# A change to a kernel

A Trainium2 kernel in Tile for eight cores. Each change is traced through the code before it is run; then its result is given, and at the end why.

## The inputs

From the reference program:

~~~python
kernel_name = 'mk_decoder_preln_d1_seqx_r4_fae1e5'
~~~

The reference program's inputs, by name, type and shape, before any split over the cores:

~~~text
x: bfloat16 [2, 1024, 256]
ctx_768: bfloat16 [2, 154, 192]
L0_attn_Wq: bfloat16 [256, 256]
L0_attn_bq: bfloat16 [256]
L0_attn_Wk: bfloat16 [256, 256]
L0_attn_bk: bfloat16 [256]
L0_attn_Wv: bfloat16 [256, 256]
L0_attn_bv: bfloat16 [256]
L0_attn_Wo: bfloat16 [256, 256]
L0_attn_bo: bfloat16 [256]
L0_xattn_w_q: bfloat16 [256, 1024]
L0_xattn_w_k: bfloat16 [192, 1024]
L0_xattn_w_v: bfloat16 [192, 1024]
L0_xattn_w_o: bfloat16 [1024, 256]
L0_xattn_b_o: bfloat16 [256]
L0_ffn_w_router: bfloat16 [16, 256]
L0_ffn_gate_up_proj: bfloat16 [16, 256, 1024]
L0_ffn_down_proj: bfloat16 [16, 512, 256]
L0_ffn_w_gate: bfloat16 [512, 256]
L0_ffn_w_up: bfloat16 [512, 256]
L0_ffn_w_down: bfloat16 [256, 512]
~~~

## The kernel

This version passes the check below.

~~~python
import concourse.bass as bass
import concourse.tile as tile
from concourse import mybir
from concourse.libnrt import PhysicalAddress, logical_to_physical_core_id
from concourse.kernels.custom_comms.operand import get_peer_info
ACT = mybir.ActivationFunctionType
ALU = mybir.AluOpType
AX = mybir.AxisListType
F32, F16, BF = mybir.dt.float32, mybir.dt.float16, mybir.dt.bfloat16
C = 64
def input_shard_spec():
    return {"x": ("core_a", None, None), "ctx_768": ("core_a", None, None)}
def kernel(tc, ins, outs):
    nc = tc.nc
    from contextlib import ExitStack
    with ExitStack() as es:
        body(nc, tc, ins, outs[0], es)
def body(nc, tc, ins, out, es):
    V, S, G, T, SP = nc.vector, nc.scalar, nc.gpsimd, nc.tensor, nc.sync
    cst = es.enter_context(tc.sbuf_pool(name="cst", bufs=1))
    wk = es.enter_context(tc.sbuf_pool(name="wk", bufs=2))
    ps = es.enter_context(tc.psum_pool(name="ps", bufs=2))
    front_cm = tc.sbuf_pool(name="front", bufs=1)
    front = front_cm.__enter__()
    NE_ = 9
    n_ = [0]
    def sb(shape, dt, name):
        return cst.tile(shape, dt, name=name)
    def fr(shape, dt, name):
        return front.tile(shape, dt, name=name)
    def tmp(shape, dt, tag, bufs=2):
        n_[0] += 1
        return wk.tile(shape, dt, name=f"{tag}_{n_[0]}", tag=tag, bufs=bufs)
    def ftmp(shape, dt, tag, bufs=2):
        n_[0] += 1
        return front.tile(shape, dt, name=f"{tag}_{n_[0]}", tag=tag, bufs=bufs)
    def psS(shape=(128, 1024), dt=F32):
        n_[0] += 1
        return ps.tile(list(shape), dt, name=f"S{n_[0]}", tag="S", bufs=2)
    def psM(shape=(128, 512), dt=F32):
        n_[0] += 1
        return ps.tile(list(shape), dt, name=f"M{n_[0]}", tag="M", bufs=2)
    def psA(shape=(128, 512), dt=F32):
        n_[0] += 1
        return ps.tile(list(shape), dt, name=f"A{n_[0]}", tag="A", bufs=2)
    x = ins["x"][0]
    x_all = fr([128, 8, 256], BF, "x_all")
    xq = fr([128, 2, 256], BF, "xq")
    xqv = x.rearrange("(t p j) d -> j p t d", p=128, j=4)
    def load_x(i, n):
        SP.dma_start(out=x_all[:, i:i + n, :], in_=x[128 * i:128 * (i + n)].rearrange("(t p) d -> p t d", p=128))
    jv = S.partition_id() % 4
    load_x(0, 1)
    S.dma_start(out=xq[:, 0, :], in_=xqv[bass.ds(jv, 1), :, 0, :].rearrange("a p d -> (a p) d"))
    load_x(1, 2)
    load_x(3, 1)
    S.dma_start(out=xq[:, 1, :], in_=xqv[bass.ds(jv, 1), :, 1, :].rearrange("a p d -> (a p) d"))
    def loadw(name, rows, cols, nm, eng=None, al=None):
        k = rows // 128
        w = (al or sb)([128, k, cols], BF, nm)
        (eng or SP).dma_start(out=w[:], in_=ins[name].rearrange("(k p) n -> p k n", p=128))
        return w
    Wk_ = loadw("L0_attn_Wk", 256, 256, "Wk_", S, al=fr)
    Wq_ = loadw("L0_attn_Wq", 256, 256, "Wq_", S, al=fr)
    bq = fr([128, 2], BF, "bq")
    SP.dma_start(out=bq[:], in_=ins["L0_attn_bq"].rearrange("(t p) -> p t", p=128), allow_slow_non_contiguous=True)
    bv = fr([128, 2], BF, "bv")
    SP.dma_start(out=bv[:], in_=ins["L0_attn_bv"].rearrange("(t p) -> p t", p=128), allow_slow_non_contiguous=True)
    ctx = ins["ctx_768"][0]
    cx0 = fr([128, 192], BF, "cx0")
    cx1 = fr([128, 192], BF, "cx1")
    SP.dma_start(out=cx0[:], in_=ctx[0:128, :])
    SP.dma_start(out=cx1[0:26, :], in_=ctx[128:154, :])
    wk2 = fr([128, 2, 1024], BF, "wk2")
    wv2 = fr([128, 2, 1024], BF, "wv2")
    def load_w2(w, nm):
        SP.dma_start(out=w[:, 0, :], in_=ins[nm][0:128, :])
        SP.dma_start(out=w[0:64, 1, :], in_=ins[nm][128:192, :])
    load_w2(wk2, "L0_xattn_w_k")
    load_x(4, 2)
    load_x(6, 2)
    Wv_ = loadw("L0_attn_Wv", 256, 256, "Wv_", S, al=fr)
    load_w2(wv2, "L0_xattn_w_v")
    def ones_select(shape, dt, name, sels):
        t = sb(shape, dt, name)
        G.memset(t[:], 1.0)
        for pat, base, cm, op in sels:
            G.affine_select(out=t[:], in_=t[:], pattern=pat, compare_op=op, fill=0.0, base=base, channel_multiplier=cm)
        return t
    idh = ones_select([128, 128], F16, "idh", [([[1, 128]], 0, -1, ALU.is_equal)])
    mhalf = sb([128, 2], F32, "mhalf")
    G.memset(mhalf[:], -0.5)
    dum = sb([128, 1], F32, "dum")
    S.activation(dum[:], mhalf[:, 0:1], ACT.Exp)
    idb = ones_select([128, 128], BF, "idb", [([[1, 128]], 0, -1, ALU.is_equal)])
    hm = ones_select([128, 8, 32], F16, "hm", [([[-16, 8], [0, 32]], 0, 1, ALU.is_ge),
                                               ([[16, 8], [0, 32]], 15, -1, ALU.is_ge)])
    wide = sb([128, 33, 4], BF, "wide")
    G.memset(wide[:], 1.0)
    G.affine_select(out=wide[:], in_=wide[:], pattern=[[4, 33], [1, 4]], compare_op=ALU.is_ge, fill=0.0,
                    base=0, channel_multiplier=-1)
    for w in (wk2, wv2):
        G.memset(w[64:128, 1, :], 0.0)
    def ln_stats(xt, mv, dep=None):
        st = tmp([128, 6], F32, "st")
        i = V.bn_stats(out=st[:], in_=xt)
        if dep is not None:
            after(i, dep)
        V.bn_aggr(out=mv, in_=st[:])
    def rstd_of(var, n, tag):
        r = tmp([128, n], F32, tag + "r", 4)
        v = tmp([128, n], F32, tag + "v", 4)
        V.tensor_scalar(out=v[:], in0=var, scalar1=1e-5, scalar2=None, op0=ALU.add)
        G.tensor_tensor(out=r[:], in0=v[:], in1=mhalf[:, 0:n], op=ALU.pow)
        return r
    KZ = sb([128, 8, 2, 128], F16, "KZ")
    KRf = sb([128, 1280], F16, "KRf")
    KR = KRf[:, 0:1024].rearrange("p (g a n) -> p g a n", g=4, a=2)
    V2 = sb([128, 16, 65], F16, "V2")
    VR = sb([128, 4, 4, 65], F16, "VR")
    def prep_ctx():
        cT = fr([128, 2, 154], BF, "cT")
        G.memset(cT[64:128, 1, :], 0.0)
        pt = psM([128, 2, 256], BF)
        T.transpose(pt[:, 0, 0:128], cx0[:, 0:128], idb[:])
        T.transpose(pt[0:64, 1, 0:128], cx0[:, 128:192], idb[:])
        T.transpose(pt[:, 0, 128:154], cx1[0:26, 0:128], idb[0:26, 0:26])
        T.transpose(pt[0:64, 1, 128:154], cx1[0:26, 128:192], idb[0:26, 0:26])
        V.tensor_copy(cT[:, 0, :], pt[:, 0, 0:154])
        V.tensor_copy(cT[0:64, 1, :], pt[0:64, 1, 0:154])
        cT4 = fr([128, 2, 4, 32], BF, "cT4")
        G.memset(cT4[:], 0.0)
        for i in range(4):
            G.tensor_copy(cT4[:, :, i, 0:26], cT[:, :, 128:154])
        yield
        G.memset(KZ[:], 0.0)
        G.memset(KRf[:], 0.0)
        for g in range(4):
            pk = psM([128, 2, 256])
            for mm in range(2):
                m = 2 * g + mm
                for k in range(2):
                    mi = T.matmul(pk[:, mm, 0:154], lhsT=wk2[:, k, 128 * m:128 * m + 128], rhs=cT[:, k, :], start=k == 0, stop=k == 1)
                    after(mi, tr1)
            ks = ftmp([128, 2, 154], F16, "ks")
            V.tensor_copy(ks[:], pk[:, :, 0:154])
            for e in range(2):
                rows = slice(64 * e, 64 * e + 64)
                G.tensor_copy(KZ[rows, 2 * g:2 * g + 2, e, :], ks[rows, :, 0:128])
                b = 256 * g + 32 * e
                G.tensor_copy(KRf[rows, b:b + 384].rearrange("p (a n) -> p a n", a=2)[:, :, 0:26], ks[rows, :, 128:154])
            yield
        G.memset(VR[:], 0.0)
        G.memset(V2[:, :, 64:65], 1.0)
        for i in range(4):
            G.memset(VR[32 * i:32 * i + 26, :, i, 64:65], 1.0)
        for c in range(2):
            cs = slice(512 * c, 512 * c + 512)
            pv1 = psM([128, 512])
            for k in range(2):
                T.matmul(pv1[:], lhsT=cT[:, k, 0:128], rhs=wv2[:, k, cs], start=k == 0, stop=k == 1)
            V.tensor_copy(V2[:, 8 * c:8 * c + 8, 0:64], pv1[:].rearrange("p (h d) -> p h d", d=64))
            yield
            pv2 = psM([128, 512])
            for k in range(2):
                T.matmul(pv2[:], lhsT=cT4[:, k].rearrange("p a b -> p (a b)"), rhs=wv2[:, k, cs], start=k == 0, stop=k == 1)
            for i in range(4):
                rows = slice(32 * i, 32 * i + 32)
                V.tensor_copy(VR[rows, 2 * c:2 * c + 2, i, 0:64],
                              pv2[rows, :].rearrange("p (g i d) -> p g i d", g=2, i=4)[:, :, i, :])
            yield
    xnT = fr([128, 2, 1024], F16, "xnT")
    xqT = fr([128, 2, 256], F16, "xqT")
    KT = fr([128, 2, 1024], F16, "KT")
    QB = fr([128, 2, 8, 256], F16, "QB")
    Va = fr([128, 8, 16, 17], F16, "Va")
    bqf = sb([128, 2], F32, "bqf")
    def after(inst, dep):
        tc.add_manual_dep(inst.ins, dep.ins.name, mybir.DependencyInfo(
            mybir.DependencyClass.NoSync, mybir.DependencyReason.DATA), reason="order")
    def xt_of(i):
        return x_all[:, i, :] if i < 8 else xq[:, i - 8, :]
    def front_stats(grp, dep=None):
        m = tmp([128, 2, 2], F32, "mv", 5)
        for a, i in enumerate(grp):
            ln_stats(xt_of(i), m[:, a, :], dep)
        return m, rstd_of(m[:, :, 1], 2, "ln1")
    def front_xT(grp, mr, psf, cp):
        m, r = mr
        for a, i in enumerate(grp):
            xn = ftmp([128, 256], F16, "xn", 4)
            last = V.tensor_scalar(out=xn[:], in0=xt_of(i), scalar1=m[:, a, 0:1], scalar2=r[:, a:a + 1],
                                   op0=ALU.subtract, op1=ALU.mult)
            pt = psf([128, 2, 128], F16)
            for k in range(2):
                lastT = T.transpose(pt[:, k, :], xn[:, 128 * k:128 * k + 128], idh[:])
            cp(xnT[:, :, 128 * i:128 * i + 128] if i < 8 else xqT[:, :, 128 * (i - 8):128 * (i - 7)], pt[:])
        return last, lastT
    def kproj(i, n, psf):
        pk = psf([128, 2, 128 * n])
        for t in range(2):
            for k in range(2):
                T.matmul(pk[:, t, :], lhsT=Wk_[:, k, 128 * t:128 * t + 128], rhs=xnT[:, k, 128 * i:128 * (i + n)],
                         start=k == 0, stop=k == 1)
        V.tensor_copy(KT[:, :, 128 * i:128 * (i + n)], pk[:])
    def qproj(qt, psf):
        pq = psf([128, 2, 128])
        qT = ftmp([128, 2, 128], F16, "qT")
        for t in range(2):
            for k in range(2):
                T.matmul(pq[:, t, :], lhsT=Wq_[:, k, 128 * t:128 * t + 128], rhs=xqT[:, k, 128 * qt:128 * qt + 128],
                         start=k == 0, stop=k == 1)
            S.activation(qT[:, t, :], pq[:, t, :], ACT.Identity, bias=bqf[:, t:t + 1])
        for t in range(2):
            V.tensor_tensor(out=QB[:, t, :, 128 * qt:128 * qt + 128].rearrange("p i (a b) -> p i a b", b=32),
                            in0=qT[:, t, :].rearrange("p (a b) -> p a b", b=32).unsqueeze(1).to_broadcast([128, 8, 4, 32]),
                            in1=hm[:].unsqueeze(2).to_broadcast([128, 8, 4, 32]), op=ALU.mult)
    def vproj(i, psf):
        pv_ = psf([128, 256])
        for k in range(2):
            T.matmul(pv_[:], lhsT=xnT[:, k, 128 * i:128 * i + 128], rhs=Wv_[:, k, :], start=k == 0, stop=k == 1)
        V.tensor_copy(Va[:, i, :, 0:16], pv_[:].rearrange("p (h d) -> p h d", h=16))
    m0 = front_stats((0, 1))
    m1 = front_stats((8, 2))
    V.tensor_copy(bqf[:], bq[:])
    front_xT((0, 1), m0, psM, S.copy)
    ap1, tr1 = front_xT((8, 2), m1, psA, S.copy)
    qproj(0, psA)
    kproj(0, 1, psA)
    m2 = front_stats((3, 9), ap1)
    cmask = sb([128, 32], BF, "cmask")
    S.copy(cmask[:], wide[:, 0:32, bass.ds(jv, 1)].rearrange("p a b -> p (a b)"))
    G.memset(Va[:, :, :, 16:17], 1.0)
    def front_rest():
        kproj(1, 2, psM)
        yield
        vproj(0, psM)
        front_xT((3, 9), m2, psM, V.tensor_copy)
        m3 = front_stats((4, 5), ap1)
        yield
        vproj(1, psM)
        kproj(3, 1, psM)
        yield
        vproj(2, psM)
        m4 = front_stats((6, 7), ap1)
        yield
        vproj(3, psM)
        yield
        qproj(1, psM)
        front_xT((4, 5), m3, psM, V.tensor_copy)
        yield
        kproj(4, 2, psM)
        front_xT((6, 7), m4, psM, V.tensor_copy)
        yield
        kproj(6, 2, psM)
        yield
        for i in range(4, 8):
            vproj(i, psM)
            yield
    brow = sb([128, 2, 256], BF, "brow")
    G.memset(brow[:], 0.0)
    SP.dma_start(out=brow[0:1, 0, :], in_=ins["L0_attn_bo"].rearrange("(a n) -> a n", a=1))
    SP.dma_start(out=brow[0:1, 1, :], in_=ins["L0_xattn_b_o"].rearrange("(a n) -> a n", a=1))
    Wo_ = loadw("L0_attn_Wo", 256, 256, "Wo_")
    wq2 = loadw("L0_xattn_w_q", 256, 1024, "wq2")
    wo2 = loadw("L0_xattn_w_o", 1024, 256, "wo2")
    wrn = fr([16, 256], BF, "wrn")
    SP.dma_start(out=wrn[:], in_=ins["L0_ffn_w_router"][:, :])
    wgn = loadw("L0_ffn_w_gate", 512, 256, "wgn", al=fr)
    wun = loadw("L0_ffn_w_up", 512, 256, "wun", al=fr)
    wdn = loadw("L0_ffn_w_down", 256, 512, "wdn", al=fr)
    egu, edn = {}, {}
    def load_expert(e, al):
        egu[e] = al([128, 2, 1024], BF, f"egu{e}")
        edn[e] = al([128, 4, 256], BF, f"edn{e}")
        SP.dma_start(out=egu[e][:], in_=ins["L0_ffn_gate_up_proj"][e].rearrange("(k p) n -> p k n", p=128))
        SP.dma_start(out=edn[e][:], in_=ins["L0_ffn_down_proj"][e].rearrange("(k p) n -> p k n", p=128))
    for e in range(NE_):
        load_expert(e, sb)
    Pz = {}
    for o in (32, 64, 96):
        for r in range(2):
            Pz[o, r] = fr([128, 8, 128], BF, f"Pz{o}_{r}")
            G.memset(Pz[o, r][:, :, 0:o], 0.0)
    E0 = sb([128, 128], BF, "E0")
    G.memset(E0[:], 0.0)
    G.memset(E0[0:1, :], 1.0)
    def late_consts():
        U = ones_select([128, 128], BF, "U", [([[1, 128]], -1, -1, ALU.is_ge)])
        on128 = sb([128, 128], BF, "on128")
        G.memset(on128[:], 1.0)
        iota_s = sb([128, 1024], F16, "iota_s")
        G.iota(iota_s[:], [[1, 1024]], base=0, channel_multiplier=0, allow_small_or_imprecise_dtypes=True)
        pidx = sb([128, 8], F32, "pidx")
        G.iota(pidx[:], [[128, 8]], base=0, channel_multiplier=1, allow_small_or_imprecise_dtypes=True)
        return U, on128, iota_s, pidx
    def prep_res():
        bvb = fr([128, 2, 128], BF, "bvb")
        ib = V.tensor_copy(bvb[:], bv[:].unsqueeze(2).to_broadcast([128, 2, 128]))
        after(ib, ap1)
        pb = psM([128, 256])
        for t in range(2):
            T.matmul(pb[:], lhsT=bvb[:, t, :], rhs=Wo_[:, t, :], start=t == 0, stop=False)
        T.matmul(pb[:], lhsT=E0[:], rhs=brow[:, 0, :], start=False, stop=True)
        xr = sb([128, 2, 256], F32, "xr")
        for t in range(2):
            V.tensor_add(xr[:, t, :], xq[:, t, :], pb[:])
        return xr
    def prep_ffn():
        def tr(dst, srcs):
            pt = psA([128, len(srcs), 128], BF)
            for a, s in enumerate(srcs):
                T.transpose(pt[:, a, :], s, idb[:])
            V.tensor_copy(dst, pt[:])
        wgT = sb([128, 2, 512], BF, "wgT")
        wuT = sb([128, 2, 512], BF, "wuT")
        for wT, wn in ((wgT, wgn), (wuT, wun)):
            for k in range(2):
                tr(wT[:, k, :].rearrange("p (a b) -> p a b", a=4), [wn[:, a, 128 * k:128 * k + 128] for a in range(4)])
        wdT = sb([128, 4, 256], BF, "wdT")
        for k in range(2):
            tr(wdT[:, :, 128 * k:128 * k + 128], [wdn[:, k, 128 * a:128 * a + 128] for a in range(4)])
        return wgT, wuT, wdT
    def prep_router():
        wrT = sb([128, 2, 16], BF, "wrT")
        pt = psA([128, 2, 16], BF)
        for k in range(2):
            T.transpose(pt[:, k, :], wrn[:, 128 * k:128 * k + 128], idb[0:16, 0:16])
        S.copy(wrT[:], pt[:])
        return wrT
    pvps = [psA([128, 16, 17]) for _ in range(2)]
    x1 = sb([128, 2, 256], F32, "x1")
    nz = {32: 0, 64: 0, 96: 0}
    def scores(qt, kb, t):
        d = kb - 4 * qt
        o = max(0, 32 * d)
        s_ = psS([128, 8, 128])
        for a in range(0, 8, 4):
            T.matmul(s_[:, a:a + 4, o:], lhsT=KT[:, t, 128 * kb:128 * kb + 128],
                     rhs=QB[:, t, a:a + 4, 128 * qt + o:128 * qt + 128], start=True, stop=True)
        if o:
            P = Pz[o, nz[o] % 2]
            nz[o] += 1
        else:
            P = ftmp([128, 8, 128], BF, "P0", 3)
        S.activation(P[:, :, o:], s_[:, :, o:], ACT.Exp, scale=0.25)
        if d >= 0:
            V.tensor_tensor(out=P[:, :, o:o + 32], in0=P[:, :, o:o + 32],
                            in1=cmask[:].unsqueeze(1).to_broadcast([128, 8, 32]), op=ALU.mult)
        return P
    def pv(qt, kb, t, P):
        for h in range(8):
            T.matmul(pvps[qt][:, 8 * t + h, :], lhsT=P[:, h, :], rhs=Va[:, kb, 8 * t + h, :],
                     start=kb == 0 and t == 0 and h == 0, stop=kb == 4 * qt + 3 and t == 1 and h == 7, skip_group_check=True)
    def attention(units):
        prev = None
        for u in units:
            P = scores(*u)
            yield
            if prev:
                pv(*prev)
            prev = (*u, P)
        pv(*prev)
    def attn_out(qt):
        rl = tmp([128, 16, 1], F32, "rl")
        V.reciprocal(rl[:], pvps[qt][:, :, 16:17])
        y = tmp([128, 16, 16], F16, "y")
        V.tensor_mul(y[:], pvps[qt][:, :, 0:16], rl[:].to_broadcast([128, 16, 16]))
        yf = y[:].rearrange("p h d -> p (h d)")
        yield
        pt = psM([128, 2, 128], F16)
        for k in range(2):
            T.transpose(pt[:, k, :], yf[:, 128 * k:128 * k + 128], idh[:])
        yT = tmp([128, 2, 128], F16, "yT")
        V.tensor_copy(yT[:], pt[:])
        yield
        po = psM([128, 256])
        for k in range(2):
            T.matmul(po[:], lhsT=yT[:, k, :], rhs=Wo_[:, k, :], start=k == 0, stop=k == 1)
        V.tensor_add(x1[:, qt, :], xr[:, qt, :], po[:])
        yield
    x2 = sb([128, 2, 256], F32, "x2")
    def norm_T(src, tag):
        m_ = tmp([128, 2], F32, "mvq")
        ln_stats(src, m_[:])
        r = rstd_of(m_[:, 1:2], 1, "lnq")
        xn = tmp([128, 256], F16, tag)
        V.tensor_scalar(out=xn[:], in0=src, scalar1=m_[:, 0:1], scalar2=r[:], op0=ALU.subtract, op1=ALU.mult)
        yield
        pt = psM([128, 2, 128], F16)
        for k in range(2):
            T.transpose(pt[:, k, :], xn[:, 128 * k:128 * k + 128], idh[:])
        return xn, pt
    def cross(qt, alt):
        _, pt = yield from norm_T(x1[:, qt, :], "xn1")
        xT = tmp([128, 2, 128], F16, "xT")
        V.tensor_copy(xT[:], pt[:])
        yield
        q2 = tmp([128, 8, 128], F16, "q2")
        P2 = tmp([128, 16, 128], BF, "P2")
        PR = tmp([128, 4, 128], BF, "PR")
        for a in range(2):
            pq = psM([128, 4, 128])
            for m in range(4):
                for k in range(2):
                    T.matmul(pq[:, m, :], lhsT=wq2[:, k, 128 * (4 * a + m):128 * (4 * a + m) + 128], rhs=xT[:, k, :],
                             start=k == 0, stop=k == 1)
            for b in range(2):
                (alt if b else V.tensor_copy)(q2[:, 4 * a + 2 * b:4 * a + 2 * b + 2, :], pq[:, 2 * b:2 * b + 2, :])
            yield
        for half in range(2):
            s_ = psS([128, 8, 128])
            for a in range(8):
                h = 8 * half + a
                T.matmul(s_[:, a, :], lhsT=KZ[:, h // 2, h % 2, :], rhs=q2[:, h // 2, :], start=True, stop=True)
                if a % 4 == 3:
                    S.activation(P2[:, h - 3:h + 1, :], s_[:, a - 3:a + 1, :], ACT.Exp, scale=0.125)
            if half == 0:
                sr = psM([128, 4, 128])
                for g in range(4):
                    for mm in range(2):
                        T.matmul(sr[:, g, :], lhsT=KR[:, g, mm, :], rhs=q2[:, 2 * g + mm, :], start=mm == 0, stop=mm == 1)
                S.activation(PR[:], sr[:], ACT.Exp, scale=0.125)
            yield
        y = tmp([128, 16, 64], F16, "y2", 2)
        yf = y[:].rearrange("p h d -> p (h d)")
        yT = tmp([128, 8, 128], F16, "y2T", 2)
        rl = tmp([128, 16, 1], F32, "rl2")
        for g in range(4):
            o_ = psM([128, 4, 65])
            for i in range(4):
                T.matmul(o_[:, i, :], lhsT=P2[:, 4 * g + i, :], rhs=V2[:, 4 * g + i, :], start=i == 0, stop=False,
                         skip_group_check=True)
            T.matmul(o_[:].rearrange("p i d -> p (i d)"), lhsT=PR[:, g, :], rhs=VR[:, g].rearrange("p i d -> p (i d)"),
                     start=False, stop=True, skip_group_check=True)
            hs = slice(4 * g, 4 * g + 4)
            V.reciprocal(rl[:, hs, :], o_[:, :, 64:65])
            V.tensor_mul(y[:, hs, :], o_[:, :, 0:64], rl[:, hs, :].to_broadcast([128, 4, 64]))
            yield
            pt = psM([128, 2, 128], F16)
            for m in range(2):
                T.transpose(pt[:, m, :], yf[:, 128 * (2 * g + m):128 * (2 * g + m) + 128], idh[:])
            alt(yT[:, 2 * g:2 * g + 2, :], pt[:])
            yield
        po = psM([128, 256])
        for m in range(8):
            T.matmul(po[:], lhsT=yT[:, m, :], rhs=wo2[:, m, :], start=m == 0, stop=False)
        T.matmul(po[:], lhsT=E0[:], rhs=brow[:, 1, :], start=False, stop=True)
        V.tensor_add(x2[:, qt, :], x1[:, qt, :], po[:])
        if qt:
            S.activation(dum[:], rl[:, 15, :], ACT.Silu)
        yield
    xn2 = [None, None]
    x2T = sb([128, 2, 2, 128], F16, "x2T")
    oh = sb([128, 2, 16], BF, "oh")
    idx = sb([128, 2], F32, "idx")
    sc = sb([128, 2], F32, "sc")
    def route(qt):
        xn, pt = yield from norm_T(x2[:, qt, :], f"xn2{qt}")
        xn2[qt] = xn
        V.tensor_copy(x2T[:, :, qt, :], pt[:])
        lg = psM([128, 16])
        for k in range(2):
            T.matmul(lg[:], lhsT=x2T[:, k, qt, :], rhs=wrT[:, k, :], start=k == 0, stop=k == 1)
        ls = tmp([128, 16], F32, "ls")
        V.tensor_copy(ls[:], lg[:])
        m8 = tmp([128, 8], F32, "m8")
        V.max(out=m8[:], in_=ls[:])
        i8 = tmp([128, 8], mybir.dt.uint32, "i8")
        V.max_index(out=i8[:], in_max=m8[:], in_values=ls[:])
        V.tensor_copy(idx[:, qt:qt + 1], i8[:, 0:1])
        V.tensor_scalar(out=oh[:, qt, :], in0=iota_s[:, 0:16], scalar1=idx[:, qt:qt + 1], scalar2=None, op0=ALU.is_equal)
        th = tmp([128, 1], F32, "th")
        S.activation(th[:], m8[:, 0:1], ACT.Tanh, scale=0.5)
        V.tensor_scalar(out=sc[:, qt:qt + 1], in0=th[:], scalar1=0.5, scalar2=0.5, op0=ALU.mult, op1=ALU.add)
        yield
    def ltm(shape, dt, tag, bufs=2):
        n_[0] += 1
        return late.tile(shape, dt, name=f"{tag}_{n_[0]}", tag=tag, bufs=bufs)
    slot = sb([128, 2], F32, "slot")
    pos = sb([128, 2], F32, "pos")
    def dispatch():
        D = []
        sbc = psM([128, 256])
        for qt in range(2):
            pp = psM([128, 16])
            T.matmul(pp[:], lhsT=U[:], rhs=oh[:, qt, :], start=True, stop=qt == 0)
            if qt:
                T.matmul(pp[:], lhsT=on128[:], rhs=oh[:, 0, :], start=False, stop=True)
            jk = tmp([128, 16], F32, "jk")
            V.scalar_tensor_tensor(out=jk[:], in0=pp[:], scalar=1.0, in1=oh[:, qt, :], op0=ALU.mult, op1=ALU.mult,
                                   accum_out=pos[:, qt:qt + 1])
            V.scalar_tensor_tensor(out=slot[:, qt:qt + 1], in0=idx[:, qt:qt + 1], scalar=float(C), in1=pos[:, qt:qt + 1],
                                   op0=ALU.mult, op1=ALU.add)
            d = ltm([128, 1024], F16, "D")
            V.tensor_scalar(out=d[:], in0=iota_s[:], scalar1=slot[:, qt:qt + 1], scalar2=sc[:, qt:qt + 1],
                            op0=ALU.is_equal, op1=ALU.mult)
            D.append(d)
            sl = tmp([128, 128], F16, "sl")
            V.tensor_scalar(out=sl[:], in0=on128[:], scalar1=slot[:, qt:qt + 1], scalar2=None, op0=ALU.mult)
            T.matmul(sbc[:, 128 * qt:128 * qt + 128], lhsT=sl[:], rhs=idh[:], start=True, stop=True)
        sbs = tmp([128, 256], F16, "sbs")
        V.tensor_copy(sbs[:], sbc[:])
        for k in range(2):
            px = psS()
            for c in range(2):
                for qt in range(2):
                    T.matmul(px[:, 512 * c:512 * c + 512], lhsT=xn2[qt][:, 128 * k:128 * k + 128],
                             rhs=D[qt][:, 512 * c:512 * c + 512], start=qt == 0, stop=qt == 1)
            for c in range(2):
                (V.tensor_copy if c else S.copy)(Xd[:, k, 512 * c:512 * c + 512], px[:, 512 * c:512 * c + 512])
        for j in range(8):
            V.tensor_scalar(out=DT[:, j, :], in0=sbs[:], scalar1=pidx[:, j:j + 1], scalar2=None, op0=ALU.is_equal)
    oacc = []
    def shared():
        for qt in range(2):
            oacc.append(psA([128, 256]))
        pg = psS([128, 4, 256])
        pu = psS([128, 4, 256])
        for p_, w in ((pg, wgT), (pu, wuT)):
            for f in range(4):
                for k in range(2):
                    T.matmul(p_[:, f, :], lhsT=w[:, k, 128 * f:128 * f + 128],
                             rhs=x2T[:, k].rearrange("p a b -> p (a b)"), start=k == 0, stop=k == 1)
        sg = ltm([128, 4, 256], BF, "sg")
        S.activation(sg[:], pg[:], ACT.Silu)
        hT = ltm([128, 4, 256], BF, "hT")
        V.tensor_mul(hT[:], sg[:], pu[:])
        for qt in range(2):
            for f in range(4):
                T.matmul(oacc[qt][:], lhsT=hT[:, f, 128 * qt:128 * qt + 128], rhs=wdT[:, f, :], start=f == 0, stop=False,
                         skip_group_check=True)
    def experts():
        for pr in range(8):
            gu = psS([128, 2, 8, C])
            hs = ltm([128, 2, 4, C], BF, "hs")
            for a in range(2):
                e = 2 * pr + a
                for m in range(8):
                    for k in range(2):
                        T.matmul(gu[:, a, m, :], lhsT=egu[e][:, k, 128 * m:128 * m + 128], rhs=Xd[:, k, C * e:C * e + C],
                                 start=k == 0, stop=k == 1)
            sg = ltm([128, 2, 4, C], BF, "sge")
            S.activation(sg[:], gu[:, :, 0:4, :], ACT.Silu)
            V.tensor_mul(hs[:], sg[:], gu[:, :, 4:8, :])
            py = psM([128, 256])
            for f in range(4):
                for a in range(2):
                    T.matmul(py[64 * a:64 * a + 64, :], lhsT=hs[:, a, f, :], rhs=edn[2 * pr + a][:, f, :],
                             start=f == 0, stop=f == 3)
            ys = ltm([128, 256], F16 if False else BF, "ys")
            S.copy(ys[:], py[:])
            for qt in range(2):
                T.matmul(oacc[qt][:], lhsT=DT[:, pr, 128 * qt:128 * qt + 128], rhs=ys[:], start=False, stop=pr == 7,
                         skip_group_check=True)
    def chain(*gens):
        for g in gens:
            yield from g
    def call(f):
        f()
        yield
    def run(main, fill=()):
        fill = iter(fill)
        for _ in main:
            next(fill, None)
        for _ in fill:
            pass
    def steps(g, n):
        while True:
            for i in range(n):
                if next(g, g) is g:
                    return
            yield
    rest = front_rest()
    run(attention([(0, kb, t) for kb in range(4) for t in range(2)]), steps(rest, 2))
    xr = prep_res()
    U, on128, iota_s, pidx = late_consts()
    wrT = prep_router()
    c0 = chain(attn_out(0), cross(0, V.tensor_copy))
    att = attention([(1, kb, t) for kb in range(8) for t in range(2)])
    pc = prep_ctx()
    for n, _ in enumerate(att):
        next(pc, None)
        if n < 7:
            next(c0, None)
    c1 = chain(attn_out(1), cross(1, S.copy))
    for _ in range(3):
        next(c1)
    run(c1, chain(c0, route(0)))
    wgT, wuT, wdT = prep_ffn()
    front_cm.__exit__(None, None, None)
    late = es.enter_context(tc.sbuf_pool(name="late", bufs=1, reuse_waits="tile"))
    def lt(shape, dt, name):
        return late.tile(shape, dt, name=name)
    for e in range(NE_, 16):
        load_expert(e, lt)
    DT = lt([128, 8, 256], F16, "DT")
    Xd = lt([128, 2, 1024], F16, "Xd")
    run(route(1))
    dispatch()
    shared()
    experts()
    ob = sb([128, 2, 256], BF, "ob")
    for qt in range(2):
        V.tensor_add(ob[:, qt, :], x2[:, qt, :], oacc[qt][:])
    gather(nc, tc, ob, out, lt)
def gather(nc, tc, ob, out, sb):
    SP = nc.sync
    gath = sb([128, 2, 2, 4, 256], BF, "gath")
    ov = out.rearrange("b (t p j) d -> b t p j d", p=128, j=4)
    NE = 4
    with tc.collective(replica_groups=[list(range(8))], shared_outs=[gath[:]], sems=1) as cc:
        recv = cc.sems[0]
        for arm in tc.SwitchCoreId([mybir.EngineType.Pool], n=128):
            r = arm.logical % 8
            dst = PhysicalAddress.from_phys(
                logical_to_physical_core_id(arm.logical - r, arm.node_id_4), node_id=arm.node_id_4)
            peer = get_peer_info(arm.pa, dst)
            mask, n = 0, 0
            for i in range(16):
                if peer.peer_dma_mask >> i & 1 and n < NE:
                    mask |= 1 << i
                    n += 1
            assert n == NE
            for t in range(2):
                cc.remote_dma(gath[:, r // 4, t, r % 4, :], ob[:, t, :], remote_sem=recv, pid=dst.pnc, routing_id=dst.rid,
                              dma_engine_mask=mask)
            if r == 0:
                cc.wait_inc(recv, 16 * NE, acquire=[gath[:]])
    pid = SP.partition_id()
    with tc.If(pid == 0):
        for b in range(2):
            for t in range(2):
                SP.dma_start(out=ov[b, t], in_=gath[:, b, t])
~~~

## The check

Each version is built for the chip and then run in the instruction-level simulator with its race detector on. The run must end, and the outputs must be finite and agree with the reference within bounds. A version can fail by a data race, a semaphore race, a deadlock, NaN or inf, wrong values, a read of memory that it has not written, or a refusal by the build. The simulator fills memory that was never written with NaN and refuses most reads of bytes that still belong to an earlier tile. Tile gives a tile its slot at its first write; tiles of one tag take their slots in the order in which the code first writes them, while other ready work may be reordered; a deadlock over slots is found when the kernel is built.

## Change 1, to the kernel above

~~~diff
--- before.py
+++ after.py
@@ -143,7 +143,7 @@
                     mi = T.matmul(pk[:, mm, 0:154], lhsT=wk2[:, k, 128 * m:128 * m + 128], rhs=cT[:, k, :], start=k == 0, stop=k == 1)
                     after(mi, tr1)
             ks = ftmp([128, 2, 154], F16, "ks")
-            V.tensor_copy(ks[:], pk[:, :, 0:154])
+            S.copy(ks[:], pk[:, :, 0:154])
             for e in range(2):
                 rows = slice(64 * e, 64 * e + 64)
                 G.tensor_copy(KZ[rows, 2 * g:2 * g + 2, e, :], ks[rows, :, 0:128])
@@ -159,7 +159,7 @@
             pv1 = psM([128, 512])
             for k in range(2):
                 T.matmul(pv1[:], lhsT=cT[:, k, 0:128], rhs=wv2[:, k, cs], start=k == 0, stop=k == 1)
-            V.tensor_copy(V2[:, 8 * c:8 * c + 8, 0:64], pv1[:].rearrange("p (h d) -> p h d", d=64))
+            S.copy(V2[:, 8 * c:8 * c + 8, 0:64], pv1[:].rearrange("p (h d) -> p h d", d=64))
             yield
             pv2 = psM([128, 512])
             for k in range(2):
@@ -189,7 +189,7 @@
         m, r = mr
         for a, i in enumerate(grp):
             xn = ftmp([128, 256], F16, "xn", 4)
-            last = V.tensor_scalar(out=xn[:], in0=xt_of(i), scalar1=m[:, a, 0:1], scalar2=r[:, a:a + 1],
+            last = (G if 4 <= i < 8 else V).tensor_scalar(out=xn[:], in0=xt_of(i), scalar1=m[:, a, 0:1], scalar2=r[:, a:a + 1],
                                    op0=ALU.subtract, op1=ALU.mult)
             pt = psf([128, 2, 128], F16)
             for k in range(2):
@@ -212,14 +212,14 @@
                          start=k == 0, stop=k == 1)
             S.activation(qT[:, t, :], pq[:, t, :], ACT.Identity, bias=bqf[:, t:t + 1])
         for t in range(2):
-            V.tensor_tensor(out=QB[:, t, :, 128 * qt:128 * qt + 128].rearrange("p i (a b) -> p i a b", b=32),
+            (G if qt else V).tensor_tensor(out=QB[:, t, :, 128 * qt:128 * qt + 128].rearrange("p i (a b) -> p i a b", b=32),
                             in0=qT[:, t, :].rearrange("p (a b) -> p a b", b=32).unsqueeze(1).to_broadcast([128, 8, 4, 32]),
                             in1=hm[:].unsqueeze(2).to_broadcast([128, 8, 4, 32]), op=ALU.mult)
     def vproj(i, psf):
         pv_ = psf([128, 256])
         for k in range(2):
             T.matmul(pv_[:], lhsT=xnT[:, k, 128 * i:128 * i + 128], rhs=Wv_[:, k, :], start=k == 0, stop=k == 1)
-        V.tensor_copy(Va[:, i, :, 0:16], pv_[:].rearrange("p (h d) -> p h d", h=16))
+        (S.copy if i >= 4 else V.tensor_copy)(Va[:, i, :, 0:16], pv_[:].rearrange("p (h d) -> p h d", h=16))
     m0 = front_stats((0, 1))
     m1 = front_stats((8, 2))
     V.tensor_copy(bqf[:], bq[:])
@@ -266,9 +266,9 @@
     wo2 = loadw("L0_xattn_w_o", 1024, 256, "wo2")
     wrn = fr([16, 256], BF, "wrn")
     SP.dma_start(out=wrn[:], in_=ins["L0_ffn_w_router"][:, :])
-    wgn = loadw("L0_ffn_w_gate", 512, 256, "wgn", al=fr)
-    wun = loadw("L0_ffn_w_up", 512, 256, "wun", al=fr)
-    wdn = loadw("L0_ffn_w_down", 256, 512, "wdn", al=fr)
+    wgn = loadw("L0_ffn_w_gate", 512, 256, "wgn")
+    wun = loadw("L0_ffn_w_up", 512, 256, "wun")
+    wdn = loadw("L0_ffn_w_down", 256, 512, "wdn")
     egu, edn = {}, {}
     def load_expert(e, al):
         egu[e] = al([128, 2, 1024], BF, f"egu{e}")
@@ -310,8 +310,8 @@
         def tr(dst, srcs):
             pt = psA([128, len(srcs), 128], BF)
             for a, s in enumerate(srcs):
-                T.transpose(pt[:, a, :], s, idb[:])
-            V.tensor_copy(dst, pt[:])
+                after(T.transpose(pt[:, a, :], s, idb[:]), lastS[-1])
+            (S.copy if n_[0] % 2 else V.tensor_copy)(dst, pt[:])
         wgT = sb([128, 2, 512], BF, "wgT")
         wuT = sb([128, 2, 512], BF, "wuT")
         for wT, wn in ((wgT, wgn), (wuT, wun)):
@@ -331,13 +331,15 @@
     pvps = [psA([128, 16, 17]) for _ in range(2)]
     x1 = sb([128, 2, 256], F32, "x1")
     nz = {32: 0, 64: 0, 96: 0}
+    lastS = []
     def scores(qt, kb, t):
         d = kb - 4 * qt
         o = max(0, 32 * d)
         s_ = psS([128, 8, 128])
         for a in range(0, 8, 4):
-            T.matmul(s_[:, a:a + 4, o:], lhsT=KT[:, t, 128 * kb:128 * kb + 128],
+            mi = T.matmul(s_[:, a:a + 4, o:], lhsT=KT[:, t, 128 * kb:128 * kb + 128],
                      rhs=QB[:, t, a:a + 4, 128 * qt + o:128 * qt + 128], start=True, stop=True)
+        lastS.append(mi)
         if o:
             P = Pz[o, nz[o] % 2]
             nz[o] += 1
@@ -426,21 +428,26 @@
         yf = y[:].rearrange("p h d -> p (h d)")
         yT = tmp([128, 8, 128], F16, "y2T", 2)
         rl = tmp([128, 16, 1], F32, "rl2")
-        for g in range(4):
-            o_ = psM([128, 4, 65])
-            for i in range(4):
-                T.matmul(o_[:, i, :], lhsT=P2[:, 4 * g + i, :], rhs=V2[:, 4 * g + i, :], start=i == 0, stop=False,
-                         skip_group_check=True)
-            T.matmul(o_[:].rearrange("p i d -> p (i d)"), lhsT=PR[:, g, :], rhs=VR[:, g].rearrange("p i d -> p (i d)"),
-                     start=False, stop=True, skip_group_check=True)
-            hs = slice(4 * g, 4 * g + 4)
-            V.reciprocal(rl[:, hs, :], o_[:, :, 64:65])
-            V.tensor_mul(y[:, hs, :], o_[:, :, 0:64], rl[:, hs, :].to_broadcast([128, 4, 64]))
-            yield
-            pt = psM([128, 2, 128], F16)
-            for m in range(2):
-                T.transpose(pt[:, m, :], yf[:, 128 * (2 * g + m):128 * (2 * g + m) + 128], idh[:])
-            alt(yT[:, 2 * g:2 * g + 2, :], pt[:])
+        for half in range(2):
+            o_ = psS([128, 2, 512])
+            ov = [o_[:, b, 0:260].rearrange("p (i d) -> p i d", d=65) for b in range(2)]
+            for b in range(2):
+                g = 2 * half + b
+                for i in range(4):
+                    T.matmul(ov[b][:, i, :], lhsT=P2[:, 4 * g + i, :], rhs=V2[:, 4 * g + i, :], start=i == 0, stop=False,
+                             skip_group_check=True)
+                T.matmul(o_[:, b, 0:260], lhsT=PR[:, g, :], rhs=VR[:, g].rearrange("p i d -> p (i d)"),
+                         start=False, stop=True, skip_group_check=True)
+                hs = slice(4 * g, 4 * g + 4)
+                V.reciprocal(rl[:, hs, :], ov[b][:, :, 64:65])
+                V.tensor_mul(y[:, hs, :], ov[b][:, :, 0:64], rl[:, hs, :].to_broadcast([128, 4, 64]))
+            yield
+            pt = psM([128, 4, 128], F16)
+            for b in range(2):
+                for m in range(2 * b, 2 * b + 2):
+                    mm = 4 * half + m
+                    T.transpose(pt[:, m, :], yf[:, 128 * mm:128 * mm + 128], idh[:])
+                alt(yT[:, 4 * half + 2 * b:4 * half + 2 * b + 2, :], pt[:, 2 * b:2 * b + 2, :])
             yield
         po = psM([128, 256])
         for m in range(8):
@@ -462,12 +469,10 @@
         lg = psM([128, 16])
         for k in range(2):
             T.matmul(lg[:], lhsT=x2T[:, k, qt, :], rhs=wrT[:, k, :], start=k == 0, stop=k == 1)
-        ls = tmp([128, 16], F32, "ls")
-        V.tensor_copy(ls[:], lg[:])
         m8 = tmp([128, 8], F32, "m8")
-        V.max(out=m8[:], in_=ls[:])
+        V.max(out=m8[:], in_=lg[:])
         i8 = tmp([128, 8], mybir.dt.uint32, "i8")
-        V.max_index(out=i8[:], in_max=m8[:], in_values=ls[:])
+        V.max_index(out=i8[:], in_max=m8[:], in_values=lg[:])
         V.tensor_copy(idx[:, qt:qt + 1], i8[:, 0:1])
         V.tensor_scalar(out=oh[:, qt, :], in0=iota_s[:, 0:16], scalar1=idx[:, qt:qt + 1], scalar2=None, op0=ALU.is_equal)
         th = tmp([128, 1], F32, "th")
@@ -479,53 +484,56 @@
         return late.tile(shape, dt, name=f"{tag}_{n_[0]}", tag=tag, bufs=bufs)
     slot = sb([128, 2], F32, "slot")
     pos = sb([128, 2], F32, "pos")
-    def dispatch():
-        D = []
+    D, px = [], []
+    def dispatch(qt):
+        pp = psM([128, 16])
+        T.matmul(pp[:], lhsT=U[:], rhs=oh[:, qt, :], start=True, stop=qt == 0)
+        if qt:
+            T.matmul(pp[:], lhsT=on128[:], rhs=oh[:, 0, :], start=False, stop=True)
+        jk = tmp([128, 16], F32, "jk")
+        V.scalar_tensor_tensor(out=jk[:], in0=pp[:], scalar=1.0, in1=oh[:, qt, :], op0=ALU.mult, op1=ALU.mult,
+                               accum_out=pos[:, qt:qt + 1])
+        V.scalar_tensor_tensor(out=slot[:, qt:qt + 1], in0=idx[:, qt:qt + 1], scalar=float(C), in1=pos[:, qt:qt + 1],
+                               op0=ALU.mult, op1=ALU.add)
+        d = ltm([128, 1024], F16, "D")
+        V.tensor_scalar(out=d[:], in0=iota_s[:], scalar1=slot[:, qt:qt + 1], scalar2=sc[:, qt:qt + 1],
+                        op0=ALU.is_equal, op1=ALU.mult)
+        D.append(d)
+        yield
+        for c in range(2):
+            if qt == 0:
+                px.append(psS([128, 2, 512]))
+            for k in range(2):
+                T.matmul(px[c][:, k, :], lhsT=xn2[qt][:, 128 * k:128 * k + 128], rhs=d[:, 512 * c:512 * c + 512],
+                         start=qt == 0, stop=qt == 1)
+            if qt:
+                V.tensor_copy(Xd[:, 0, 512 * c:512 * c + 512], px[c][:, 0, :])
+                S.copy(Xd[:, 1, 512 * c:512 * c + 512], px[c][:, 1, :])
+        yield
+    def onehot_T():
         sbc = psM([128, 256])
         for qt in range(2):
-            pp = psM([128, 16])
-            T.matmul(pp[:], lhsT=U[:], rhs=oh[:, qt, :], start=True, stop=qt == 0)
-            if qt:
-                T.matmul(pp[:], lhsT=on128[:], rhs=oh[:, 0, :], start=False, stop=True)
-            jk = tmp([128, 16], F32, "jk")
-            V.scalar_tensor_tensor(out=jk[:], in0=pp[:], scalar=1.0, in1=oh[:, qt, :], op0=ALU.mult, op1=ALU.mult,
-                                   accum_out=pos[:, qt:qt + 1])
-            V.scalar_tensor_tensor(out=slot[:, qt:qt + 1], in0=idx[:, qt:qt + 1], scalar=float(C), in1=pos[:, qt:qt + 1],
-                                   op0=ALU.mult, op1=ALU.add)
-            d = ltm([128, 1024], F16, "D")
-            V.tensor_scalar(out=d[:], in0=iota_s[:], scalar1=slot[:, qt:qt + 1], scalar2=sc[:, qt:qt + 1],
-                            op0=ALU.is_equal, op1=ALU.mult)
-            D.append(d)
             sl = tmp([128, 128], F16, "sl")
             V.tensor_scalar(out=sl[:], in0=on128[:], scalar1=slot[:, qt:qt + 1], scalar2=None, op0=ALU.mult)
             T.matmul(sbc[:, 128 * qt:128 * qt + 128], lhsT=sl[:], rhs=idh[:], start=True, stop=True)
         sbs = tmp([128, 256], F16, "sbs")
         V.tensor_copy(sbs[:], sbc[:])
-        for k in range(2):
-            px = psS()
-            for c in range(2):
-                for qt in range(2):
-                    T.matmul(px[:, 512 * c:512 * c + 512], lhsT=xn2[qt][:, 128 * k:128 * k + 128],
-                             rhs=D[qt][:, 512 * c:512 * c + 512], start=qt == 0, stop=qt == 1)
-            for c in range(2):
-                (V.tensor_copy if c else S.copy)(Xd[:, k, 512 * c:512 * c + 512], px[:, 512 * c:512 * c + 512])
         for j in range(8):
             V.tensor_scalar(out=DT[:, j, :], in0=sbs[:], scalar1=pidx[:, j:j + 1], scalar2=None, op0=ALU.is_equal)
     oacc = []
     def shared():
         for qt in range(2):
             oacc.append(psA([128, 256]))
-        pg = psS([128, 4, 256])
-        pu = psS([128, 4, 256])
-        for p_, w in ((pg, wgT), (pu, wuT)):
-            for f in range(4):
+        hT = ltm([128, 4, 256], BF, "hT")
+        for f in range(4):
+            pgu = psM([128, 2, 256])
+            for a, w in enumerate((wgT, wuT)):
                 for k in range(2):
-                    T.matmul(p_[:, f, :], lhsT=w[:, k, 128 * f:128 * f + 128],
+                    T.matmul(pgu[:, a, :], lhsT=w[:, k, 128 * f:128 * f + 128],
                              rhs=x2T[:, k].rearrange("p a b -> p (a b)"), start=k == 0, stop=k == 1)
-        sg = ltm([128, 4, 256], BF, "sg")
-        S.activation(sg[:], pg[:], ACT.Silu)
-        hT = ltm([128, 4, 256], BF, "hT")
-        V.tensor_mul(hT[:], sg[:], pu[:])
+            sg = ltm([128, 256], BF, "sg")
+            S.activation(sg[:], pgu[:, 0, :], ACT.Silu)
+            V.tensor_mul(hT[:, f, :], sg[:], pgu[:, 1, :])
         for qt in range(2):
             for f in range(4):
                 T.matmul(oacc[qt][:], lhsT=hT[:, f, 128 * qt:128 * qt + 128], rhs=wdT[:, f, :], start=f == 0, stop=False,
@@ -548,7 +556,7 @@
                 for a in range(2):
                     T.matmul(py[64 * a:64 * a + 64, :], lhsT=hs[:, a, f, :], rhs=edn[2 * pr + a][:, f, :],
                              start=f == 0, stop=f == 3)
-            ys = ltm([128, 256], F16 if False else BF, "ys")
+            ys = ltm([128, 256], BF, "ys")
             S.copy(ys[:], py[:])
             for qt in range(2):
                 T.matmul(oacc[qt][:], lhsT=DT[:, pr, 128 * qt:128 * qt + 128], rhs=ys[:], start=False, stop=pr == 7,
@@ -581,13 +589,8 @@
     pc = prep_ctx()
     for n, _ in enumerate(att):
         next(pc, None)
-        if n < 7:
+        if n < 11:
             next(c0, None)
-    c1 = chain(attn_out(1), cross(1, S.copy))
-    for _ in range(3):
-        next(c1)
-    run(c1, chain(c0, route(0)))
-    wgT, wuT, wdT = prep_ffn()
     front_cm.__exit__(None, None, None)
     late = es.enter_context(tc.sbuf_pool(name="late", bufs=1, reuse_waits="tile"))
     def lt(shape, dt, name):
@@ -596,9 +599,13 @@
         load_expert(e, lt)
     DT = lt([128, 8, 256], F16, "DT")
     Xd = lt([128, 2, 1024], F16, "Xd")
+    c1 = chain(attn_out(1), cross(1, S.copy))
+    run(c1, chain(c0, route(0), dispatch(0)))
+    wgT, wuT, wdT = prep_ffn()
     run(route(1))
-    dispatch()
+    run(dispatch(1))
     shared()
+    onehot_T()
     experts()
     ob = sb([128, 2, 256], BF, "ob")
     for qt in range(2):
~~~

### Trace

**Step 1. The hunks, in diff order.**
- `prep_ctx`: the `ks` and `V2` evacuations move from Vector to `S.copy`. They read PSUM tag M.
- `front_xT`: `xn` for tiles 4 to 7 is computed on GpSimd, from SBUF to SBUF.
- `qproj`: the `QB` multiply for qt=1 moves to GpSimd.
- `vproj`: `Va` copies for i>=4 go to ScalarE.
- `wgn`, `wun`, `wdn` leave pool `front` for `cst`.
- `prep_ffn`: an order edge to `lastS[-1]`, and copies alternate between engines.
- `scores`: records the last matmul in `lastS`.
- `cross`: the PV part uses two `psS([128, 2, 512])` tiles instead of four `psM` tiles.
- `route`: `max` and `max_index` read PSUM `lg` directly.
- `dispatch(qt)` becomes a generator. `px` holds two tag-S tiles, started at qt=0 and finished at qt=1. `onehot_T` is split off.
- `shared`: `pgu` on tag M.
- The `ys` dtype expression is simplified with the same result.
- Driver: `n < 11`, earlier exit of `front`, and `dispatch(0)` placed in the fill of `c1`.

**Step 2. ScalarE copies in `prep_ctx` and `vproj`.** `S.copy(ks[:], pk[:, :, 0:154])` reads fp32 PSUM and writes F16 SBUF. The Trainium skill's PSUM page allows ScalarE reads of PSUM at element alignment. The F16 targets are in SBUF, so the 4-byte PSUM write rule is not touched.

**Step 3. GpSimd operands.** Does either moved instruction touch PSUM? `xt_of(i)` is `x_all`, `m` and `r` are `tmp` tiles, and `xn` is a `front` tile, all in SBUF. In `qproj`, `qT`, `hm` and `QB` are SBUF as well. `last` from groups (4,5) and (6,7) is not captured; `ap1` comes from group (8,2), still on Vector for i=8 and i=2. Closed.

**Step 4. Lifetime of `wgn`, `wun`, `wdn`.** `prep_ffn()` now runs after `front_cm.__exit__`. Its sources come from `loadw(..., "wgn")` with `al=None`, so `sb` gives them to `cst`, which lives to the end. Do `c0` or `c1` read `front` after the exit? They use `pvps`, `xr`, `Wo_`, `wq2`, `KZ`, `KR`, `V2`, `VR`, `wo2`, `brow`, all in `cst` or PSUM. `pc` has 1+4+4 = 9 yields and gets 16 calls, so it ends before the exit.

**Step 5. Space.** `cst` grows by 3 x 2048 = 6144 bytes. `front` shrinks by as much, and `late` shrinks by 3072 (`sg` goes from 2 x 2048 to 2 x 512). `late` is 7 x 6144 + 4096 + 4096 + 8192 + 4096 + 1024 + 4096 + 2048 + 2048 + 1024 = 73728, more than `front` at about 64 KB. `cst` adds to about 101160 and `wk` to about 31300. The sum is about 206200 against about 212800, so small-tile padding still fits. No refusal is seen here.

**Step 6. New PSUM shapes.** `psS([128, 2, 512])` in fp32 is 4096 bytes, two banks. `o_[:, b, 0:260]` is 1040 bytes within bank b. Each bank has its own `start=i == 0` followed by `start=False` writes, so groups do not clear each other. `px[c][:, k, :]` is 2048 bytes, one bank per k, started at qt=0 and continued at qt=1; nobody else may own that slot in between. In `pgu`, a=0 finishes before a=1 starts in the shared bank, so clearing bits loses no sum.

**Step 7. `route` on PSUM.** `V.max(out=m8[:], in_=lg[:])` has one PSUM input. `max_index` takes `m8` from SBUF and `lg` from PSUM, so one PSUM tensor. Legal.

**Step 8. Names.** `lastS`, `D`, `px`, `late`, `Xd` and `DT` all exist before the code that uses them first runs. `n_` is still the name counter.

**Step 9. Slots of tag S.** `psS` has `bufs=2`. After `dispatch(0)` both slots hold `px[0]` and `px[1]`, and their last readers are `V.tensor_copy(Xd[:, 0, ...` and `S.copy(Xd[:, 1, ...` under `if qt:`, in `dispatch(1)`. Does any tag-S tile come in between? That needs the yields counted.

`attn_out` has 3 yields. `cross` has norm_T 1, xT 1, q2 2, score halves 2, output halves 2 x 2 = 4, and the final 1, together 11. So `c0` and `c1` have 14 each.

The attention loop runs 16 trips, and `c0` advances on n = 0..10, 11 calls. Call 11 stops after the `pt` of output half 0. Left in `c0` are yields 12, 13 and 14.

**Step 10. `run(c1, chain(c0, route(0), dispatch(0)))` by hand.** Each trip advances `c1` first, then the fill.
- Trip 1: `c1` computes y; fill: `c0` yield 12, an `o_` on tag S.
- Trip 2: `c1` yT; `c0` yield 13.
- Trip 3: `c1` writes `x1[:, 1]`; `c0` yield 14.
- Trip 4: `c1` norm_T; `route(0)` norm_T yield.
- Trip 5: `c1` xT; `route(0)` ends its work.
- Trip 6: `c1` q2 a=0; `dispatch(0)` first yield, with `D[0]`.
- Trip 7: `c1` q2 a=1; `dispatch(0)` second part: `px.append(psS(...))` twice, with both tiles written by matmul.
- Trip 8: `c1` score half 0: `s_ = psS([128, 8, 128])`.
- Trips 9, 10 and 12: three more `psS` tiles.

**Step 11. Can trip 8 obtain a slot?** First writes within a tag follow code order, so `px[0]` and `px[1]` precede this `s_`. With two slots, `s_` needs the release of `px[0]` or `px[1]`. Either release waits for the `dispatch(1)` copies, which follow matmuls reading `xn2[1]` and `D[1]`. Those come from `route(1)` on `x2[:, 1, :]`, which `cross(1)` writes only after its P2, computed from this very `s_`. The chain s_ -> x2[1] -> xn2[1] -> release of px[0] or px[1] -> s_ is closed. Reordering other ready work cannot break it.

**Step 12. Remaining places.** In `shared`, `oacc` on tag A follows the `prep_ffn` transposes, whose copies release them. The edge to `lastS[-1]` points backward to a score matmul that needs nothing from `prep_ffn` or later code, so it adds no cycle. `experts` would take tag S only after `dispatch(1)`, which is harmless on its own.

**Step 13. Weighing.** Operand, space and name checks close. The tag-S cycle does not depend on timing: both slots are held by accumulators that can finish only after `cross(1)`, and `cross(1)` needs four more tag-S tiles. The forecast is that the scheduler finds a deadlock over slots when the kernel is built, before any value can be compared.

Verdict before the run: it deadlocks (chance of passing: 3 in 100).

### Result

The version deadlocked.

~~~text
concourse.bass_interp.DeadlockException: Deadlock detected!
Tile S176_1143 (needed by I-1144, InstMatmult from kernel.py::417) is waiting for a slot of tag 'S' of pool 'ps' (bufs=2); all of that tag's slots are held by S174_1137, S175_1140.
If the tiles on a line above must be live at the same time, raise bufs= for their tag or give some of them another tag.
Core 0, ins I-1145, InstMatmult from kernel.py::417 deadlocked waiting for instruction I-1144, InstMatmult from kernel.py::417 to start in instruction I-1145
Core 0, ins I-1146, InstMatmult from kernel.py::417 deadlocked waiting for instruction I-1144, InstMatmult from kernel.py::417 to start in instruction I-1146
Core 0, ins I-1148, InstActivation from kernel.py::419 deadlocked waiting for instruction I-1144, InstMatmult from kernel.py::417 to complete in instruction I-1148
Core 0, ins I-1148, InstActivation from kernel.py::419 deadlocked waiting for instruction I-1146, InstMatmult from kernel.py::417 to complete in instruction I-1148
Core 0, ins I-1148, InstActivation from kernel.py::419 deadlocked waiting for instruction I-1147, InstMatmult 
~~~

## Trying a fix

Steps 9 to 11 found it. `S174_1137` and `S175_1140` are `px[0]` and `px[1]`, holding both slots; `S176_1143` is the score tile `s_` of `cross(1)`, whose matmul `I-1144` cannot start. `px` must be opened only after `cross(1)`; `D[0]` may stay early.

~~~diff
--- before.py
+++ after.py
@@ -601,5 +601,7 @@
     Xd = lt([128, 2, 1024], F16, "Xd")
     c1 = chain(attn_out(1), cross(1, S.copy))
-    run(c1, chain(c0, route(0), dispatch(0)))
+    d0 = dispatch(0)
+    run(c1, chain(c0, route(0), call(lambda: next(d0))))
+    run(d0)
     wgT, wuT, wdT = prep_ffn()
     run(route(1))
~~~

All tag-S tiles of `cross(1)` now precede `px[0]` and `px[1]` in the code, and none is taken before `dispatch(1)` releases both: `prep_ffn` uses tag A, `route(1)` tag M. `D` still has two slots, and the space total stays near 206200 of about 212800. What remains is a second fault in the moved GpSimd work or PSUM reads that the deadlock hid; none is seen. Chance of passing: 88 in 100.

The patched version passed the check.

The run confirms that the build and every check now pass; the patched version was not run on a chip. The patch cures the cycle and keeps `D[0]` early. It gives up placing the `px` matmuls for `qt` 0 inside the fill of `c1`. "`px` must be opened only after `cross(1)`" is too strict: after the `o_` tile of trip 12, `cross(1)` takes no further tag-S tile.

## Why change 1 failed

The rule comes from the check's statement: a tile takes its slot at first write, in code order within a tag, and `bufs=2` gives tag S two slots. When open accumulators hold every slot of a tag, and their evacuation depends on a later tile of that tag, none of them can be released. In the starting kernel `dispatch()` ran after `run(route(1))` and evacuated each `px` itself, so no slot was held over `cross(1)`.

On a chip. The build stops while the instructions are being ordered, so no program exists and nothing reaches a chip.

The trace in hindsight. The forecast was right, by the real cause. Steps 9 to 11 decided it, and they hold: 14 yields in each of `c0` and `c1`, 11 calls of `c0` in the attention loop, `px` in trip 7 and the blocked `s_` in trip 8. The patched version keeps the GpSimd operands, the PSUM reads in `route`, the pool move of `wgn`, `wun` and `wdn`, and the `lastS` edge, so the doubts closed in steps 2 to 8 and 12 are also settled for the simulator. The space figures of step 5 were approximate, but that version fits.

To carry over. When an accumulator tile is opened in one generator call and evacuated in a later one, count the yields and list each tile of its tag first written in between. If the evacuation depends on those tiles and the accumulators fill all `bufs`, the build deadlocks.
